# A change to a kernel

A Trainium2 kernel in raw Bass. Each change is traced through the code before it is run; then its result is given, and at the end why.

## The inputs

From the reference program:

~~~python
kernel_name = 'mk_sandwich_d4_jaxref_r4_fef1c5'
~~~

The reference program's inputs, by name, type and shape:

~~~text
L0_attn_x: float32 [8, 512, 256]
L0_attn_norm1_w: float32 [256]
L0_attn_norm2_w: float32 [256]
L0_attn_conv_w: float32 [256, 4]
L0_attn_conv_b: float32 [256]
L0_attn_wq: float32 [256, 256]
L0_attn_wk: float32 [256, 256]
L0_attn_wv: float32 [256, 256]
L0_attn_wb: float32 [256, 16]
L0_attn_wa: float32 [256, 16]
L0_attn_wo: float32 [256, 256]
L0_attn_wg: float32 [256, 691]
L0_attn_wu: float32 [256, 691]
L0_attn_wd: float32 [691, 256]
L0_ffn_router_w: float32 [256, 16]
L0_ffn_wg_r: float32 [16, 256, 64]
L0_ffn_wu_r: float32 [16, 256, 64]
L0_ffn_wd_r: float32 [16, 64, 256]
L0_ffn_wg_s: float32 [2, 256, 128]
L0_ffn_wu_s: float32 [2, 256, 128]
L0_ffn_wd_s: float32 [2, 128, 256]
L1_attn_fw_in_w: float32 [1024, 256]
L1_attn_fw_conv_w: float32 [512, 1, 4]
L1_attn_fw_conv_b: float32 [512]
L1_attn_fw_xproj_w: float32 [48, 512]
L1_attn_fw_dt_w: float32 [512, 16]
L1_attn_fw_dt_b: float32 [512]
L1_attn_fw_Alog: float32 [512, 16]
L1_attn_fw_Dp: float32 [512]
L1_attn_fw_out_w: float32 [256, 512]
L1_attn_bw_in_w: float32 [1024, 256]
L1_attn_bw_conv_w: float32 [512, 1, 4]
L1_attn_bw_conv_b: float32 [512]
L1_attn_bw_xproj_w: float32 [48, 512]
L1_attn_bw_dt_w: float32 [512, 16]
L1_attn_bw_dt_b: float32 [512]
L1_attn_bw_Alog: float32 [512, 16]
L1_attn_bw_Dp: float32 [512]
L1_attn_bw_out_w: float32 [256, 512]
L1_attn_proj_w: float32 [256, 512]
L1_attn_proj_b: float32 [256]
L1_attn_ln_w: float32 [256]
L1_attn_ln_b: float32 [256]
L1_ffn_router_w: float32 [8, 256]
L1_ffn_w1: float32 [8, 512, 256]
L1_ffn_w2: float32 [8, 256, 512]
L2_attn_W_hash: float32 [256, 16]
L2_attn_W_q: float32 [256, 256]
L2_attn_b_q: float32 [256]
L2_attn_W_v: float32 [256, 256]
L2_attn_b_v: float32 [256]
L2_attn_W_o: float32 [256, 256]
L2_attn_b_o: float32 [256]
L2_ffn_CB: float32 [256, 256]
L2_ffn_SCB: float32 [256]
L2_ffn_bias: float32 [256]
L3_attn_w_attn: float32 [256, 768]
L3_attn_w_proj: float32 [256, 256]
L3_attn_decay_raw: float32 [16]
L3_ffn_w_freq_real: float32 [256, 256]
L3_ffn_w_freq_imag: float32 [256, 256]
L3_ffn_bias: float32 [256]
~~~

## The kernel

This version passes the check below. Parts that the changes do not touch are left out, as marked.

~~~python
from contextlib import ExitStack
import numpy as np
import concourse.bass as bass
from concourse import mybir
F32 = mybir.dt.float32
BF16 = mybir.dt.bfloat16
I32 = mybir.dt.int32
U32 = mybir.dt.uint32
ALU = mybir.AluOpType
ACT = mybir.ActivationFunctionType
AX = mybir.AxisListType
P = 128
BATCH, SEQ, DIM = 8, 512, 256
TPB = SEQ // P
NT = BATCH * TPB
KC = DIM // P
# ... lines 17 to 21 left out
    def mark(self, ins):
        self.n += 1
        return ins.then_inc(self.sem, 1)
# ... lines 25 to 27 left out
    def link(self, ins):
        self.mark(ins)
        self.wait()
# ... lines 31 to 52 left out
        sb = lambda name, shape, dt=F32: ctx.enter_context(nc.sbuf_tensor(name, shape, dt))
        self.X = sb("X", [P, NT, DIM])
        self.ident = sb("ident", [P, P])
        self.ident_bf = sb("ident_bf", [P, P], BF16)
# ... lines 57 to 68 left out
    chain.mark(dve.scalar_tensor_tensor(out=y, in0=t, scalar=1.5, in1=y, op0=ALU.subtract, op1=ALU.mult))
# ... lines 70 to 77 left out
def norm_stage(dve, chain, core, tiles, stage, eps=LN_EPS):
# ... lines 79 to 100 left out
        last = dve.tensor_scalar(xn[:, j, :], tiles[j], core.mv[:, j, 0:1], core.rs[:, 0, j:j + 1], ALU.subtract, ALU.mult)
# ... lines 102 to 105 left out
def back_stage(dve, chain, core, b, y, stage, y_read=None):
# ... lines 107 to 111 left out
        last = dve.tensor_scalar(core.tmp[:, j, :], y[:, j, :], core.mv[:, j, 0:1], core.rs[:, 0, j:j + 1],
                                 ALU.subtract, ALU.mult)
# ... lines 114 to 121 left out
def back(dve, chain, core, b, y, y_read=None):
# ... lines 123 to 133 left out
    core.first_loaded, core.x_loaded = (ctx.enter_context(nc.semaphore(n)) for n in ("first_loaded", "x_loaded"))
# ... lines 135 to 151 left out
def epilogue(core, out_dram, rows=range(BATCH)):
# ... lines 153 to 163 left out
    HEADS, HD = 16, 16
    QK = 2 * DIM
    with ExitStack() as ctx:
        sb = lambda n, shape, dt=F32: ctx.enter_context(nc.sbuf_tensor(f"{name}_{n}", shape, dt))
# ... lines 168 to 179 left out
        pt = ps("pt", [P, KC, SEQ])
        pq = ps("pq", [P, 2, 2, SEQ])
        loaded, consts = sem("loaded"), sem("consts")
        xn_ready, turned, xs_ready, conv_ready, xc_ready = (sem(n) for n in ("xn_ready", "turned", "xs_ready", "conv_ready", "xc_ready"))
        tile_ready, tile_read, qk_ready, sq_ready, qk_done = (sem(n) for n in ("tile_ready", "tile_read", "qk_ready", "sq_ready", "qk_done"))
        chain_dve = sem("chain_dve")
        block = sem.block()
# ... lines 187 to 199 left out
            def row(b, last=False, more=True):
                pe.wait_ge(xc_ready, b + 1)
                for j in range(TPB):
                    wait_from(pe, tile_read, 3 * (TPB * b + j - 1))
                    for half, (lo, hi) in enumerate(((0, QK), (QK, 3 * DIM + 2 * HEADS))):
                        for k in range(KC):
                            done = pe.matmul(pq[:, j % 2, half, 0:hi - lo], xc[:, k, j * P:(j + 1) * P], w[:, k, lo:hi],
                                             start=k == 0, stop=k == KC - 1)
                    done.then_inc(tile_ready, 1)
                    if j == 1 and not last:
                        turn_input(b + 1)
# ... lines 211 to 249 left out
            def row(b):
                pool.wait_ge(qk_ready, TPB * (b + 1))
                wait_from(pool, qk_done, b)
                own = qkv[:, :, 0:2 * HD, bass.ds(HEADS * b, HEADS)]
                pool.tensor_tensor(sq[:, :, :, :], own, own, ALU.mult).then_inc(sq_ready, 1)
# ... lines 255 to 300 left out
            def row(b, last=False, more=True):
                if not last:
                    convolve(b + 1)
                lengths(b)
                if more:
                    dve.wait_ge(turned, b + 2)
                    front_rms(b + 2)
                chain.restart()
# ... lines 309 to 326 left out
    HEADS, HD = 16, 16
    SPANS = SEQ // P
    GROUPS = 3 * HD // 4
# ... lines 330 to 333 left out
        sb = lambda n, shape, dt=F32: ctx.enter_context(nc.sbuf_tensor(f"{name}_{n}", shape, dt))
# ... lines 335 to 348 left out
        block = sem.block()
# ... lines 350 to 468 left out
    HEADS, HD = 16, 16
    I = wg_dram.shape[1]
# ... lines 471 to 473 left out
        sb = lambda n, shape, dt=F32: ctx.enter_context(nc.sbuf_tensor(f"{name}_{n}", shape, dt))
# ... lines 475 to 478 left out
        oT = sb("oT", [P, KC, SEQ])
# ... lines 480 to 483 left out
        wo, wg, wu = sb("wo", [P, KC, DIM]), sb("wg", [P, KC, I]), sb("wu", [P, KC, I])
        wd, nw = sb("wd", [P, NB, DIM]), sb("nw", [P, KC])
        sq = sb("sq", [P, TPB])
        pt = ps("pt", [P, KC, SEQ])
        pgu = ps("pgu", [P, 2, 2, SEQ])
        py = ps("py", [P, TPB, DIM])
        loaded = sem("loaded")
        os_ready, o_sent, oT_ready, mix_ready, hn_ready, hn_sent, hnT_ready = (
            sem(n) for n in ("os_ready", "o_sent", "oT_ready", "mix_ready", "hn_ready", "hn_sent", "hnT_ready"))
        gu_ready, silu_ready, mid_ready, y_ready, y_read, chain_dve = (
            sem(n) for n in ("gu_ready", "silu_ready", "mid_ready", "y_ready", "y_read", "chain_dve"))
        block = sem.block()
# ... lines 496 to 504 left out
        LOADS = 16 * (4 + NB)
        @block.gpsimd
        def _(pool):
            def row(b):
                wait_from(pool, o_sent, b)
                pool.tensor_copy(os[:, :, :].rearrange("p j (h e) -> p j h e", e=HD),
                                 o[:, :, :, bass.ds(HEADS * b, HEADS)].rearrange("p j e h -> p j h e")).then_inc(os_ready, 1)
# ... lines 512 to 576 left out
            def row(b, p, first=False, last=False, more=True):
                for m in range(NB):
                    act.wait_ge(gu_ready, NB * b + m + 1)
                    wait_from(act, mid_ready, NB * b + m - 1)
                    act.activation(act_g[0:sizes[m], m % 2, :], pgu[0:sizes[m], m % 2, 0, :], ACT.Silu).then_inc(silu_ready, 1)
                    if m == AT_OUTPUTS and not last:
                        copy_outputs(b + 1)
                    if m == AT_NORMALISED and not last:
                        copy_normalised(b + 1, 1 - p)
# ... lines 586 to 654 left out
def wait_from(eng, sem, value):
    if not isinstance(value, int) or value > 0:
        eng.wait_ge(sem, value)
# ... lines 658 to 662 left out
    AT_TURN, AT_LOGITS, AT_WEIGHTS = 3, 5, 7
    name = "moe0"
    with ExitStack() as ctx:
        sb = lambda n, shape, dt=F32: ctx.enter_context(nc.sbuf_tensor(f"{name}_{n}", shape, dt))
# ... lines 667 to 675 left out
        prob = sb("prob", [P, TPB, E])
        total = sb("total", [P, 4, TPB])
        best = sb("best", [P, TPB, 8])
        at = sb("at", [P, TPB, 8], U32)
# ... lines 680 to 689 left out
        py = ps("py", [P, TPB, DIM])
        router_loaded, loaded, consts = sem("router_loaded"), sem("loaded"), sem("consts")
        xn_ready, turned, xT_ready = sem("xn_ready"), sem("turned"), sem("xT_ready")
# ... lines 693 to 696 left out
        block = sem.block()
# ... lines 698 to 786 left out
            def row(b, p, first=False, last=False, more=True):
                for m in range(NB):
                    act.wait_ge(gu_ready, NB * b + m + 1)
                    wait_from(act, h_ready, NB * b + m - 1)
                    act.activation(act_g[:, m % 2, :], pgu[:, m % 2, 0, :], ACT.Silu).then_inc(silu_ready, 1)
                    if last:
                        continue
                    if 0 <= m - AT_TURN < KC:
                        copy_input(b + 1, 1 - p, m - AT_TURN)
                    if m == AT_LOGITS + 1:
                        exps(b + 1)
                    if m == AT_WEIGHTS:
                        copy_weights(b + 1, 1 - p)
# ... lines 800 to 862 left out
def mamba_direction(core, name, flipped, c_dram, part_dram, w, proj_dram, post=None):
# ... lines 864 to 866 left out
    R = w["dt_w"].shape[0]
# ... lines 868 to 873 left out
    RING = 4
# ... lines 875 to 883 left out
        sb = lambda n, shape, dt=F32: ctx.enter_context(nc.sbuf_tensor(f"{name}_{n}", shape, dt))
# ... lines 885 to 890 left out
        pick = sb("pick", [P, N, P], BF16)
# ... lines 892 to 907 left out
        py = ps("py", [P, 2, SEQ])
        pw = ps("pw", [P, 2, SEQ])
        loaded, late_loaded, consts = sem("loaded"), sem("late_loaded"), sem("consts")
# ... lines 911 to 919 left out
        block = sem.block()
        LOADS, LATE_LOADS = 16 * 6, 16 * (4 + (3 if post else 0))
# ... lines 922 to 943 left out
            def row(b):
                sp.wait_ge(c_stored, 16 * (b + 1))
                for s in range(STEPS):
                    q = s % NQ
                    wait_from(sp, hc_ready, STEPS * b + s - RING + 1)
                    sp.dma_start(Cs[:, s % RING, :, :], c_dram[b % 2, Q * q:Q * q + Q, :].rearrange("(a n) t -> a (n t)", a=1)
                                 .broadcast_to([P, Q * SEQ])).then_inc(c_loaded[s % RING], 16)
                    if s == 18 and b + 1 < BATCH:
                        store_c(b + 1)
                    if s == 6 and post and b > 0:
                        fetch(b - 1)
                    if s == 26 and not post and b > 0:
                        store(b - 1)
# ... lines 957 to 1168 left out
            def row(b, p, first=False, last=False, more=True):
                for s in range(STEPS):
                    if s + AHEAD < STEPS:
                        decay(b, p, s + AHEAD)
                    elif not last:
                        decay(b + 1, 1 - p, s + AHEAD - STEPS)
                    if s == ACT_AT["xT"] and not first:
                        tail(b - 1, 1 - p, last)
                    if not last:
                        head(b + 1, 1 - p, s)
                chain.restart()
# ... lines 1180 to 1270 left out
            def normalise(b, stage):
                if stage == 0:
                    wait_from(dve, turned, b)
                    wait_from(dve, proj_ready, 2 * (b - 2))
                front_stage(dve, chain, core, b, xn, xn_ready, stage)
# ... lines 1276 to 1368 left out
def rows_in_pairs(eng, row):
    row(0, 0, first=True)
    with eng.Fori(0, (BATCH - 4) // 2) as pair:
        row(pair * 2 + 1, 1)
        row(pair * 2 + 2, 0)
    row(BATCH - 3, 1)
    row(BATCH - 2, 0, more=False)
    row(BATCH - 1, 1, last=True, more=False)
# ... lines 1377 to 1380 left out
    part = nc.dram_tensor("part", (P, NT, DIM), F32, kind="Internal").ap()
    mamba_direction(core, "fw", False, c_rows[0], part, fw, proj_w[0:DIM, :])
    mamba_direction(core, "bw", True, c_rows[1], part, bw, proj_w[DIM:2 * DIM, :], (proj_b, ln_w, ln_b))
def expert_mlp_layer(core, router_dram, w1_dram, w2_dram):
    nc = core.nc
    E, _, H = w1_dram.shape
    HC = H // P
    UP = E * HC
    AT_TURN, AT_LOGITS = 3, 4
    name = "moe1"
    with ExitStack() as ctx:
        sb = lambda n, shape, dt=F32: ctx.enter_context(nc.sbuf_tensor(f"{name}_{n}", shape, dt))
        ps = lambda n, shape: ctx.enter_context(nc.psum_tensor(f"{name}_{n}", shape, F32))
# ... lines 1394 to 1401 left out
        at = sb("at", [P, TPB, 8], U32)
# ... lines 1403 to 1410 left out
        pt = ps("pt", [P, KC, SEQ])
        ph = ps("ph", [P, 2, SEQ])
        py = ps("py", [P, 2, TPB, DIM])
        loaded, consts = sem("loaded"), sem("consts")
        w_loaded = [sem(f"w_loaded{e}") for e in range(2)]
        xn_ready, turned, xT_ready = sem("xn_ready"), sem("turned"), sem("xT_ready")
        logits_ready, gap_ready, exps_ready = sem("logits_ready"), sem("gap_ready"), sem("exps_ready")
        up_ready, h_ready, y_ready, y_read, chain_dve = sem("up_ready"), sem("h_ready"), sem("y_ready"), sem("y_read"), sem("chain_dve")
        block = sem.block()
# ... lines 1420 to 1488 left out
            def row(b, p, first=False, last=False, more=True):
                for e in range(E):
                    wait_from(act, y_ready, E * b + e - 1)
                    for c in range(HC):
                        act.wait_ge(up_ready, UP * b + HC * e + c + 1)
                        act.activation(hT[:, e % 2, c, :], ph[:, c % 2, :], ACT.Gelu).then_inc(h_ready, 1)
                    if e == AT_TURN and not last:
                        copy_input(b + 1, 1 - p)
                    if e == AT_LOGITS + 1 and not last:
                        exp_gap(b + 1)
# ... lines 1499 to 1502 left out
        def _(dve):
# ... lines 1504 to 1518 left out
            def weigh(b, p):
                dve.wait_ge(exps_ready, b + 1)
                chain.link(dve.tensor_scalar(gap[:, 2, :], gap[:, 1, :], 1.0, None, ALU.add))
                chain.link(dve.reciprocal(share[:, 0, :], gap[:, 2, :]))
                chain.link(dve.tensor_tensor(share[:, 1, :], gap[:, 1, :], share[:, 0, :], ALU.mult))
                for i, to in enumerate((gate[:, p], second)):
                    for j in range(TPB):
                        chain.mark(dve.tensor_scalar(to[:, j, :], number[:, :], atf[:, j, i:i + 1], share[:, i, j:j + 1],
                                                     ALU.is_equal, ALU.mult))
                chain.wait()
                chain.link(dve.tensor_tensor(gate[:, p, :, :], gate[:, p, :, :], second[:, :, :], ALU.add))
            def row(b, p, first=False, last=False, more=True):
                for e in range(E):
                    dve.wait_ge(y_ready, E * b + e + 1)
                    for j in range(TPB):
# ... lines 1534 to 1536 left out
                        else:
                            ins = dve.scalar_tensor_tensor(out=acc[:, j, :], in0=py[:, e % 2, j, :], scalar=g, in1=acc[:, j, :],
# ... lines 1539 to 1552 left out
def bucket_attention_layer(core, hash_dram, wq_dram, bq_dram, wv_dram, bv_dram, wo_dram, bo_dram, limits_dram):
    nc = core.nc
    name = "lsh"
    HEADS, HD = 8, 32
    SPAN = P // HEADS
    BIG = 1e30
    SCALE = float(np.float32(1.0) / np.sqrt(HD).astype(np.float32))
    UNITS = HEADS * TPB
# ... lines 1561 to 1565 left out
    AT_BACK, AT_FRONT, AT_HOT = 25, 5, UNITS - 1
    def compared_by(slot):
        return min(UNITS, slot + min(slot, 2))
    def rounds_of(first=False, last=False, more=True, tail=False):
# ... lines 1570 to 1583 left out
        kind, part = ROUNDS[SLOT_OF_ROUND.index(slot)]
        present = rounds_of(first, last, more, tail)
        if (kind, part) not in present:
# ... lines 1587 to 1598 left out
    with ExitStack() as ctx:
        sb = lambda n, shape, dt=F32: ctx.enter_context(nc.sbuf_tensor(f"{name}_{n}", shape, dt))
        ps = lambda n, shape: ctx.enter_context(nc.psum_tensor(f"{name}_{n}", shape, F32))
        wh, wq, wv, wo = sb("wh", [P, KC, 2 * HEADS]), sb("wq", [P, KC, DIM]), sb("wv", [P, KC, DIM]), sb("wo", [P, KC, DIM])
# ... lines 1603 to 1609 left out
        stack = sb("stack", [P, 2, 2, HEADS, SEQ], BF16)
# ... lines 1611 to 1616 left out
        before = sb("before", [P, 2, SEQ], BF16)
# ... lines 1618 to 1622 left out
        top = sb("top", [P, 4, 2])
        prob = sb("prob", [P, 4, SEQ])
        probT = sb("probT", [P, 2, TPB, P])
        total, recip = sb("total", [P, 2, TPB, HEADS]), sb("recip", [P, TPB, HEADS])
        o, oT = sb("o", [P, TPB, DIM]), sb("oT", [P, KC, SEQ])
        y = core.tmp
        ranks, spare = ps("ranks", [P, SEQ]), ps("spare", [P, SEQ])
        pscore = ps("pscore", [P, 2, SEQ])
        pturn, pout = ps("pturn", [P, 2, TPB, P]), ps("pout", [P, TPB, DIM])
# ... lines 1632 to 1638 left out
        parts_dram = nc.dram_tensor("lsh_query_parts", (3, HEADS, HD, SEQ), BF16, kind="Internal").ap()
        LOADS = 16 * 8
        CONSTS = 3 + HEADS
        block = sem.block()
# ... lines 1643 to 1710 left out
        def _(pe):
            def long_step(kind, part, p, step):
                if kind == "q":
                    return pe.matmul(spare[:, :], wq[:, step, part * P:(part + 1) * P], xT[:, p, step, :], start=step == 0, stop=step == 1)
                at = (2 * part + step) * P
# ... lines 1716 to 1760 left out
            def scores(b, p, n):
# ... lines 1762 to 1769 left out
                own = slice(i * P, (i + 1) * P)
# ... lines 1771 to 1779 left out
            def weigh(b, p, n):
                h, i = n // TPB, n % TPB
                pe.wait_ge(s.copied, UNITS * b + n + 1)
                if n in (0, 2):
                    wait_from(pe, s.o_ready, 2 * (b - 1) + n // 2 + 1)
                for j in range(TPB):
                    last = pe.matmul(pout[:, i, h * HD:(h + 1) * HD], probT[:, n % 2, j, :], v[:, p, j, h * HD:(h + 1) * HD],
                                     start=j == 0, stop=j == TPB - 1)
                last.then_inc(s.pv_ready, 1)
            def row(b, p, first=False, last=False, more=True, tail=False):
                for n in range(UNITS if not tail else SLOTS_IN_TAIL):
                    old = lambda lag: (b, p, n - lag) if n >= lag else (b - 1, 1 - p, n - lag + UNITS)
                    if not tail:
                        scores(b, p, n)
                    if (n >= 3 or not first) and not (tail and n >= 3):
                        at, _, unit = old(3)
# ... lines 1796 to 1816 left out
        def _(act):
# ... lines 1818 to 1831 left out
            def exps(b, p, n):
# ... lines 1833 to 1835 left out
                act.activation(prob[:, n % 4, :], pscore[:, n % 2, :], ACT.Exp, bias=top[:, n % 4, 1:2], scale=SCALE,
                               accum_out=total[:, p, i, h:h + 1]).then_inc(s.exp_ready, 1)
# ... lines 1838 to 1841 left out
            def row(b, p, first=False, last=False, more=True, tail=False):
                for n in range(UNITS if not tail else SLOTS_IN_TAIL + 1):
                    if not tail:
                        exps(b, p, n)
                    if (n >= 3 or not first) and not (tail and n >= 3):
                        copy_turned(*((b, n - 3) if n >= 3 else (b - 1, n - 3 + UNITS)))
                    for which in rounds_in(n - 1, b, p, first, last, more, tail):
                        take_spare(*which)
# ... lines 1850 to 1854 left out
        def _(dve):
# ... lines 1856 to 1872 left out
            def compare(b, p, n):
                h, j = n // TPB, n % TPB
                own, edge = angle[:, p, j, h:h + 1], (j + 1) * P
# ... lines 1876 to 1891 left out
            def largest(b, n):
                dve.wait_ge(s.score_ready, UNITS * b + n + 1)
                chain.link(dve.reduce_max(top[:, n % 4, 0:1], pscore[:, n % 2, :], AX.X))
                dve.tensor_scalar(top[:, n % 4, 1:2], top[:, n % 4, 0:1], -SCALE, None, ALU.mult).then_inc(s.top_ready, 1)
            def divide(b, p):
                dve.wait_ge(s.pv_ready, UNITS * (b + 1))
# ... lines 1898 to 1922 left out
            dve.wait_ge(s.loaded, LOADS)
            dve.wait_ge(s.consts, CONSTS)
            for number, (kind, part, b) in enumerate(ROUNDS_AHEAD):
                take_spare(number, kind, part, b, b)
                if (kind, b) == ("hash", 0):
                    front(dve, chain, core, 1, xn, s.xn_ready)
            for n in range(UNITS):
                compare(0, 0, n)
            heat(0, 0)
            chain.restart()
            rows_in_pairs(dve, row)
            row(BATCH, 0, tail=True)
def decay_attention_layer(core, wqk_dram, wv_dram, wo_dram, decay_dram, log_dist_dram, pick_dram):
# ... lines 1936 to 1958 stand in the diff
        stack = sb("stack", [P, 2, HEADS, SEQ], BF16)
# ... lines 1960 to 1992 stand in the diff
                    sp.dma_start(parts_dram[part].rearrange("(c h) d t -> (h d) c t", c=QKC), parts[:, part, :, :]
                                 ).then_inc(s.parts_stored, 16)
                sp.wait_ge(s.parts_stored, 48 * (b + 1))
                for half, done in enumerate((s.early_loaded, s.late_loaded)):
                    wait_from(sp, s.score_ready, UNITS * b - (UNITS // 2 if half == 0 else 0))
                    heads = slice(half * HEADS // 2, (half + 1) * HEADS // 2)
                    for side in range(2):
                        for row, part in enumerate(SIDES[side]):
                            src = parts_dram[part, side * HEADS:(side + 1) * HEADS][heads]
                            sp.dma_start(stack[row * HD:(row + 1) * HD, side, heads, :], src.rearrange("h d t -> d h t")).then_inc(done, 16)
        @block.gpsimd
        def _(pool):
# ... lines 2005 to 2016 stand in the diff
                    wait_from(pool, s.parts_stored, 48 * b)
                    pool.tensor_copy(parts[:, 1, c, :], rest[:, c % 2, :]).then_inc(s.parts_mid, 1)
                    pool.wait_ge(s.parts_mid, QKC * b + c + 1)
                    pool.tensor_tensor(parts[:, 2, c, :], rest[:, c % 2, :], parts[:, 1, c, :], ALU.subtract).then_inc(s.parts_ready, 1)
# ... lines 2021 to 2070 stand in the diff
                if j == TPB - 1:
                    last.then_inc(s.v_sent, 1)
# ... lines 2073 to 2079 stand in the diff
                    pe.wait_ge(s.xT_ready, b + 1)
                if c >= 2 and k == 0:
                    pe.wait_ge(s.rest_ready, QKC * b + c - 1)
                last = pe.matmul(pt[:, c % 2, :], wqk[:, k, c * P:(c + 1) * P], xT[:, k, :], start=k == 0, stop=k == KC - 1)
                if k == KC - 1:
                    last.then_inc(s.qk_ready, 1)
            def slot(b, p, n, first=False, last=False, tail=False):
                old = lambda lag: (b, n - lag) if n >= lag else (b - 1, n - lag + UNITS)
                if not tail:
                    scores(b, n)
                if n >= 3 and not tail or n < 3 and not first:
                    turn(*old(3))
                if n == 2 and not first:
                    turn_sums(b - 1, GROUPS - 1)
# ... lines 2094 to 2110 stand in the diff
                    queries_keys(b + 1, (n - AT_QK) // KC, (n - AT_QK) % KC)
                if not last and AT_V <= n < AT_V + TPB:
                    values(b + 1, n - AT_V)
            turn_input(0)
            pe.wait_ge(s.loaded, LOADS)
# ... lines 2116 to 2126 stand in the diff
            rows_in_pairs(pe, row)
            for n in range(AT_TAKE):
                slot(BATCH, 0, n, tail=True)
        @block.scalar
        def _(act):
            chain = Chain(act, s.chain_act)
            def copy_input(b):
                act.wait_ge(s.turned, b + 1)
                wait_from(act, s.v_sent, b)
                act.activation(xT[:, :, :], pt[:, :, :], ACT.Copy).then_inc(s.xT_ready, 1)
            def high_parts(b, c):
                act.wait_ge(s.qk_ready, QKC * b + c + 1)
# ... lines 2139 to 2167 stand in the diff
                    exps(b, n)
                if n >= 3 and not tail or n < 3 and not first:
                    copy_turned(*old(3))
                if n == 2 and not first:
                    copy_sums(b - 1, GROUPS - 1)
                if n == 4 and not first:
# ... lines 2174 to 2183 stand in the diff
                    high_parts(b + 1, (n - AT_QK) // KC - 1)
                if not last and n == AT_V + TPB - 1:
                    copy_values(b + 1, 1 - p)
            copy_input(0)
            act.wait_ge(s.loaded, LOADS)
# ... lines 2189 to 2197 stand in the diff
                    slot(b, p, n, first, last)
            rows_in_pairs(act, row)
            for n in range(AT_TAKE):
                slot(BATCH, 0, n, tail=True)
        @block.vector
        def _(dve):
# ... lines 2204 to 2251 stand in the diff
                    invert_sums(b - 1, GROUPS - 1)
                if n == 8 and not first:
                    normalise(b - 1, GROUPS - 1)
                if AT_TAKE < n <= AT_TAKE + NORM_STAGES and not first:
# ... lines 2256 to 2265 stand in the diff
                    rests(b + 1, (n - AT_QK) // KC - 1)
# ... lines 2267 to 2273 stand in the diff
                chain.restart()
            rows_in_pairs(dve, row)
            for n in range(AT_TAKE + NORM_STAGES + 1):
                slot(BATCH, 0, n, tail=True)
            chain.wait()
def linear_layer(core, name, w_dram, scale_dram, bias_dram, dft=None, out_dram=None):
    nc = core.nc
    with ExitStack() as ctx:
        sb = lambda n, shape, dt=F32: ctx.enter_context(nc.sbuf_tensor(f"{name}_{n}", shape, dt))
        sem = Signals(nc, ctx, name)
        xn = sb("xn", [P, TPB, DIM])
        xT = sb("xT", [P, KC, SEQ])
        w = sb("w", [P, KC, DIM])
        bias = sb("bias", [P, DIM])
        scale = sb("scale", [P, DIM])
# ... lines 2289 to 2293 left out
        pt = ctx.enter_context(nc.psum_tensor(f"{name}_pt", [P, KC, SEQ], F32))
        py = ctx.enter_context(nc.psum_tensor(f"{name}_py", [P, TPB, DIM], F32))
        loaded, w_ready, w_acc = sem("loaded"), sem("w_ready"), sem("w_acc")
        xn_ready, turned, xT_ready, y_ready, y_read = (sem(n) for n in ("xn_ready", "turned", "xT_ready", "y_ready", "y_read"))
# ... lines 2298 to 2300 left out
        block = sem.block()
        @block.sync
        def _(sp):
            sp.dma_start(bias[:, :], row_of(bias_dram).broadcast_to([P, DIM])).then_inc(loaded, 16)
# ... lines 2305 to 2308 left out
            else:
                sp.dma_start(w[:, :, :], w_dram.rearrange("(k p) n -> p k n", p=P)).then_inc(loaded, 16)
                sp.dma_start(scale[:, :], row_of(scale_dram).broadcast_to([P, DIM])).then_inc(loaded, 16)
# ... lines 2312 to 2340 left out
            def row(b):
                pe.wait_ge(xn_ready, b + 1)
                transposes(pe, core, xn, pt, turned)
                pe.wait_ge(xT_ready, b + 1)
                if not (isinstance(b, int) and b == 0):
                    pe.wait_ge(y_read, b)
                for j in range(TPB):
                    for k in range(KC):
                        last = pe.matmul(py[:, j, :], xT[:, k, j * P:(j + 1) * P], w[:, k, :], start=k == 0, stop=k == KC - 1)
                last.then_inc(y_ready, 1)
# ... lines 2351 to 2363 left out
        def _(dve):
# ... lines 2365 to 2374 left out
            def row(b, last):
# ... lines 2376 to 2383 left out
                src = py if dft else y
                dve.tensor_tensor(y[:, :, :], src[:, :, :], bias[:, :].unsqueeze(1).broadcast_to([P, TPB, DIM]),
                                  ALU.add).then_inc(y_read, 1)
# ... lines 2387 to 2394 left out
        core = Core(nc, ctx)
# ... lines 2396 to 2412 left out
    return np.concatenate(flat, axis=1)
def shape_constants():
# ... lines 2415 to 2420 left out
    limits[:, 0:2] = 1e9
    for p in range(P):
        if p % 16 < 8:
            limits[p, 0:2] = 64 * (p % 16), 64 * (p % 16) + 64
        limits[p, 2 + p // 16 % 2] = 1e30
    distance = np.arange(P)[:, None] + (SEQ - P) - np.arange(SEQ)[None, :]
# ... lines 2427 to 2433 stand in the diff
    a = {"x": v["L0_attn_x"]}
    for n in ("conv_w", "conv_b", "norm1_w", "norm2_w", "wo", "wg", "wu", "wd"):
        a["l0a_" + n] = v["L0_attn_" + n]
    a["l0a_wqkvba"] = np.concatenate([v["L0_attn_" + n] for n in ("wq", "wk", "wv", "wb", "wa")], axis=1)
    a["l0f_router"] = v["L0_ffn_router_w"]
    a["l0f_wg"] = side_by_side(v["L0_ffn_wg_r"], v["L0_ffn_wg_s"])
# ... lines 2440 to 2477 left out
~~~

## The check

Each version is built for the chip and then run in the instruction-level simulator with its race detector on. The run must end, and the outputs must be finite and agree with the reference within bounds. A version can fail by a data race, a semaphore race, a deadlock, NaN or inf, wrong values, a read of memory that it has not written, or a refusal by the build. The simulator fills memory that was never written with NaN and refuses most reads of bytes that still belong to an earlier tile.

## Change 1, to the kernel above

~~~diff
--- before.py
+++ after.py
@@ -1936,23 +1936,28 @@
     nc = core.nc
     name = "causal"
     HEADS, HD, ROOM = 16, 16, 32
-    GROUPS = HEADS * ROOM // P
+    GROUPS, QUADS = 2, P // ROOM
+    PER_GROUP = HEADS // GROUPS
     SIDES = ((0, 0, 1, 1, 0, 2, 1, 2), (0, 1, 0, 1, 2, 0, 2, 1))
     QKC = 2 * DIM // P
-    BIG = 1e30
+    BIG, LARGEST = 1e30, 3e38
     UNITS = HEADS * TPB
-    AT_Y, AT_TAKE, AT_FRONT, AT_TURN, AT_QK, AT_V = 9, 17, 25, 38, 40, 53
-    scale_of = lambda chunk: 0.25 if chunk < DIM // P else 1.0
+    BLOCKS = UNITS // QUADS
+    RING = 3
+    AT_SUMS, AT_NORMAL, AT_Y, AT_TAKE, AT_FRONT, AT_TURN, AT_QK, AT_V = 33, 40, 9, 14, 25, 41, 43, 54
+    def unit(n):
+        block, r = n // QUADS, n % QUADS
+        return block // (2 * TPB) * PER_GROUP + 2 * r + block // TPB % 2, block % TPB
+    scale_of = lambda chunk: -0.25 if chunk < DIM // P else 1.0
     with ExitStack() as ctx:
         sb = lambda n, shape, dt=F32: ctx.enter_context(nc.sbuf_tensor(f"{name}_{n}", shape, dt))
         ps = lambda n, shape: ctx.enter_context(nc.psum_tensor(f"{name}_{n}", shape, F32))
-        wqk, wv, wo = sb("wqk", [P, KC, 2 * DIM]), sb("wv", [P, KC, DIM]), sb("wo", [P, GROUPS, DIM])
+        wqk, wv, wo = sb("wqk", [P, KC, 2 * DIM]), sb("wv", [P, KC, DIM]), sb("wo", [P, KC, DIM])
         log_dist = sb("log_dist", [P, SEQ])
         soft = sb("soft", [P, 5, HEADS])
         far = sb("far", [P, HEADS, SEQ])
-        pick = sb("pick", [4, P])
+        pick = sb("pick", [PER_GROUP, P])
         after = sb("after", [P, P])
-        after_bf = sb("after_bf", [P, P], BF16)
         xn, xT = sb("xn", [P, TPB, DIM]), sb("xT", [P, KC, SEQ])
         rest = sb("rest", [P, 2, SEQ])
         parts = sb("parts", [P, 3, QKC, SEQ], BF16)
@@ -1960,33 +1965,29 @@
         v = sb("v", [P, 2, TPB, HEADS, ROOM])
         top = sb("top", [P, 4])
         prob = sb("prob", [P, 4, SEQ])
-        probT = sb("probT", [P, 4, TPB, SEQ])
+        probT = sb("probT", [P, RING, QUADS, TPB, P])
         total = sb("total", [P, 2, TPB, HEADS])
-        recipT = sb("recipT", [4, SEQ])
+        recipT = sb("recipT", [PER_GROUP, SEQ])
         recip = sb("recip", [P, SEQ])
         oT = sb("oT", [P, GROUPS, SEQ])
         y = core.tmp
         pt, pscore = ps("pt", [P, 2, SEQ]), ps("pscore", [P, 2, SEQ])
         pturn, pout = ps("pturn", [P, 2, TPB, P]), ps("pout", [P, 2, SEQ])
-        names = ("loaded wo_loaded consts far_ready xn_ready turned xT_ready qk_ready high_ready rest_ready parts_mid parts_ready parts_stored early_loaded "
-                 "late_loaded score_ready top_ready exp_ready prob_ready turned_p copied pv_ready sums_ready recipT_sent recipT_ready "
+        names = ("loaded consts soft_sent soft_ready logs_ready far_ready xn_ready turned xT_ready qk_ready high_ready rest_ready parts_mid parts_ready parts_stored early_loaded "
+                 "late_loaded score_ready top_ready exp_ready turned_p copied pv_ready sums_ready recipT_sent recipT_ready "
                  "recip_sent recip_ready oT_ready y_ready y_taken v_sent v_ready chain_dve chain_act").split()
         sem = Signals(nc, ctx, name)
         s = type("Semaphores", (), {n: sem(n) for n in names})
         parts_dram = nc.dram_tensor("qk_parts", (3, 2 * HEADS, HD, SEQ), BF16, kind="Internal").ap()
-        LOADS = 16 * 5
+        LOADS = 16 * 6
         block = sem.block()
         @block.sync
         def _(sp):
-            for dst, src in ((wqk, wqk_dram), (wv, wv_dram)):
+            for dst, src in ((wqk, wqk_dram), (wv, wv_dram), (wo, wo_dram)):
                 sp.dma_start(dst[:, :, :], src.rearrange("(k p) n -> p k n", p=P)).then_inc(s.loaded, 16)
             sp.dma_start(log_dist[:, :], log_dist_dram).then_inc(s.loaded, 16)
             sp.dma_start(soft[:, 0, :], row_of(decay_dram).broadcast_to([P, HEADS])).then_inc(s.loaded, 16)
             sp.dma_start(pick[:, :], pick_dram).then_inc(s.loaded, 16)
-            sp.wait_ge(s.consts, 4)
-            for h in range(HEADS):
-                at = h % 4 * ROOM
-                sp.dma_start(wo[at:at + HD, h // 4, :], wo_dram[h * HD:(h + 1) * HD, :]).then_inc(s.wo_loaded, 16)
             for b in range(BATCH):
                 sp.wait_ge(s.parts_ready, QKC * (b + 1))
                 for part in range(3):
@@ -2005,12 +2006,12 @@
             pool.memset(after[:, :], 0.0).then_inc(s.consts, 1)
             pool.memset(v[:, :, :, :, :], 0.0).then_inc(s.consts, 1)
             pool.wait_ge(s.consts, 2)
-            pool.memset(v[:, :, :, :, HD:HD + 1], 1.0).then_inc(s.consts, 1)
-            pool.memset(wo[:, :, :], 0.0).then_inc(s.consts, 1)
-            pool.affine_select(out=after[:, :], in_=after[:, :], compare_op=ALU.is_ge, fill=-BIG, base=0,
+            pool.affine_select(out=after[:, :], in_=after[:, :], compare_op=ALU.is_ge, fill=BIG, base=0,
                                pattern=[[-1, P]], channel_multiplier=1).then_inc(s.consts, 1)
-            pool.wait_ge(s.consts, 5)
-            pool.tensor_copy(after_bf[:, :], after[:, :]).then_inc(s.consts, 1)
+            pool.wait_ge(s.consts, 3)
+            pool.wait_ge(s.logs_ready, HEADS)
+            edge = far[:, :, SEQ - P:]
+            pool.tensor_tensor(edge, edge, after[:, :].unsqueeze(1).broadcast_to([P, HEADS, P]), ALU.add).then_inc(s.far_ready, 1)
             for b in range(BATCH):
                 for c in range(QKC):
                     pool.wait_ge(s.rest_ready, QKC * b + c + 1)
@@ -2021,50 +2022,54 @@
         @block.tensor
         def _(pe):
             def scores(b, n):
-                h, i = n // TPB, n % TPB
+                h, i = unit(n)
                 width = (i + 1) * P
                 if n == 0:
                     pe.wait_ge(s.early_loaded, 16 * 16 * (b + 1))
                 if n == UNITS // 2:
                     pe.wait_ge(s.late_loaded, 16 * 16 * (b + 1))
-                wait_from(pe, s.exp_ready, UNITS * b + n - 1)
-                pe.matmul(pscore[:, n % 2, 0:width], stack[:, 0, h, i * P:width], stack[:, 1, h, 0:width], start=True, stop=True)
-                pe.matmul(pscore[:, n % 2, i * P:width], core.ident_bf[:, :], after_bf[:, :], start=False, stop=True,
-                          skip_group_check=True).then_inc(s.score_ready, 1)
+                wait_from(pe, s.top_ready, UNITS * b + n - 1)
+                pe.matmul(pscore[:, n % 2, 0:width], stack[:, 0, h, i * P:width], stack[:, 1, h, 0:width], start=True, stop=True
+                          ).then_inc(s.score_ready, 1)
             def turn(b, n):
-                pe.wait_ge(s.prob_ready, UNITS * b + n + 1)
+                pe.wait_ge(s.exp_ready, UNITS * b + n + 1)
                 wait_from(pe, s.copied, UNITS * b + n - 1)
-                for j in range(n % TPB + 1):
+                for j in range(unit(n)[1] + 1):
                     last = pe.transpose(pturn[:, n % 2, j, :], prob[:, n % 4, j * P:(j + 1) * P], core.ident[:, :])
                 last.then_inc(s.turned_p, 1)
-            def weigh(b, p, h, j):
+            def weigh(b, p, block, j):
+                g, e, i = block // (2 * TPB), block // TPB % 2, block % TPB
+                if j > i:
+                    return
                 if j == 0:
-                    pe.wait_ge(s.copied, UNITS * b + TPB * (h + 1))
-                if h == 0 and j == 0:
+                    pe.wait_ge(s.copied, UNITS * b + QUADS * (block + 1))
+                if block == 0 and j == 0:
                     pe.wait_ge(s.v_ready, b + 1)
-                g, at = h // 4, h % 4 * ROOM
-                if h % 4 == 0 and j == 0:
+                if block % (2 * TPB) == 0 and j == 0:
                     wait_from(pe, s.oT_ready, GROUPS * b + g - 1)
-                last = pe.matmul(pout[at:at + ROOM, g % 2, j * P:], v[:, p, j, h, :], probT[:, h % 4, j, j * P:],
-                                 start=j == 0, stop=True, skip_group_check=True)
-                if j == TPB - 1:
+                for r in range(QUADS):
+                    last = pe.matmul(pout[r * ROOM:(r + 1) * ROOM, g, i * P:(i + 1) * P], v[:, p, j, g * PER_GROUP + 2 * r + e, :],
+                                     probT[:, block % RING, r, j, :], start=e == 0 and j == 0, stop=e == 1 and j == i, skip_group_check=True)
+                if j == i:
                     last.then_inc(s.pv_ready, 1)
             def turn_sums(b, g):
                 pe.wait_ge(s.sums_ready, GROUPS * b + g + 1)
                 for i in range(TPB):
-                    last = pe.transpose(pt[0:4, 0, i * P:(i + 1) * P], total[:, 1, i, 4 * g:4 * g + 4], core.ident[:, :])
+                    last = pe.transpose(pt[0:PER_GROUP, 0, i * P:(i + 1) * P], total[:, 1, i, PER_GROUP * g:PER_GROUP * (g + 1)], core.ident[:, :])
                 last.then_inc(s.recipT_sent, 1)
             def spread_sums(b, g):
                 pe.wait_ge(s.recipT_ready, GROUPS * b + g + 1)
                 pe.matmul(pt[:, 1, :], pick[:, :], recipT[:, :], start=True, stop=True).then_inc(s.recip_sent, 1)
-            def project_out(b, j, half):
+            def project_out(b, j):
                 pe.wait_ge(s.oT_ready, GROUPS * (b + 1))
-                for g in range(GROUPS // 2 * half, GROUPS // 2 * (half + 1)):
+                for g in range(GROUPS):
                     last = pe.matmul(pt[:, j // 2, j % 2 * DIM:(j % 2 + 1) * DIM], oT[:, g, j * P:(j + 1) * P], wo[:, g, :],
                                      start=g == 0, stop=g == GROUPS - 1)
-                if j == TPB - 1 and half == 1:
+                if j == TPB - 1:
                     last.then_inc(s.y_ready, 1)
             def values(b, j):
+                if j == 0:
+                    pe.wait_ge(s.rest_ready, QKC * (b + 1))
                 for k in range(KC):
                     last = pe.matmul(pt[:, j // 2, j % 2 * DIM:(j % 2 + 1) * DIM], xT[:, k, j * P:(j + 1) * P], wv[:, k, :],
                                      start=k == 0, stop=k == KC - 1)
@@ -2073,7 +2078,7 @@
             def turn_input(b):
                 pe.wait_ge(s.xn_ready, b + 1)
                 if not isinstance(b, int) or b > 0:
-                    pe.wait_ge(s.recip_ready, GROUPS * (b - 1) + 2)
+                    pe.wait_ge(s.recip_ready, GROUPS * (b - 1) + 1)
                 transposes(pe, core, xn, pt, s.turned)
             def queries_keys(b, c, k):
                 if c == 0 and k == 0:
@@ -2094,17 +2099,17 @@
                 if n == 3 and not first:
                     spread_sums(b - 1, GROUPS - 1)
                 if n < 8 and not first:
-                    weigh(b - 1, 1 - p, HEADS - 2 + n // TPB, n % TPB)
-                if AT_Y <= n < AT_Y + 2 * TPB and not first:
-                    project_out(b - 1, (n - AT_Y) // 2, (n - AT_Y) % 2)
+                    weigh(b - 1, 1 - p, BLOCKS - 2 + n // QUADS, n % QUADS)
+                if AT_Y <= n < AT_Y + TPB and not first:
+                    project_out(b - 1, n - AT_Y)
                 if tail:
                     return
                 if n >= 8:
-                    weigh(b, p, (n - 8) // TPB, n % TPB)
-                if n >= 18 and (n - 18) % 16 == 0:
-                    turn_sums(b, (n - 18) // 16)
-                if n >= 19 and (n - 19) % 16 == 0:
-                    spread_sums(b, (n - 19) // 16)
+                    weigh(b, p, (n - 8) // QUADS, n % QUADS)
+                if n == AT_SUMS + 1:
+                    turn_sums(b, 0)
+                if n == AT_SUMS + 2:
+                    spread_sums(b, 0)
                 if not last and n == AT_TURN:
                     turn_input(b + 1)
                 if not last and AT_QK <= n < AT_QK + KC * QKC:
@@ -2116,11 +2121,8 @@
             for c in range(QKC):
                 for k in range(KC):
                     queries_keys(0, c, k)
-            pe.wait_ge(s.rest_ready, QKC)
             for j in range(TPB):
                 values(0, j)
-            pe.wait_ge(s.consts, 6)
-            pe.wait_ge(s.wo_loaded, 16 * HEADS)
             def row(b, p, first=False, last=False, more=True):
                 for n in range(UNITS):
                     slot(b, p, n, first, last)
@@ -2139,29 +2141,32 @@
                 wait_from(act, s.parts_stored, 48 * b)
                 act.activation(parts[:, 0, c, :], pt[:, c % 2, :], ACT.Copy, scale=scale_of(c)).then_inc(s.high_ready, 1)
             def exps(b, n):
-                width = (n % TPB + 1) * P
+                h, i = unit(n)
+                part = prob[:, n % 4, 0:(i + 1) * P]
                 act.wait_ge(s.top_ready, UNITS * b + n + 1)
-                wait_from(act, s.turned_p, UNITS * b + n - 3)
-                act.activation(prob[:, n % 4, 0:width], pscore[:, n % 2, 0:width], ACT.Exp,
-                               bias=top[:, n % 4:n % 4 + 1]).then_inc(s.exp_ready, 1)
+                act.activation(part, part, ACT.Exp, bias=top[:, n % 4:n % 4 + 1], scale=-1.0, accum_out=total[:, 0, i, h:h + 1]
+                               ).then_inc(s.exp_ready, 1)
             def copy_turned(b, n):
-                h, i = n // TPB, n % TPB
+                block, r, i = n // QUADS, n % QUADS, unit(n)[1]
                 act.wait_ge(s.turned_p, UNITS * b + n + 1)
-                if i == 0:
-                    wait_from(act, s.pv_ready, HEADS * b + h - 3)
-                act.activation(probT[:, h % 4, 0:i + 1, i * P:(i + 1) * P], pturn[:, n % 2, 0:i + 1, :], ACT.Copy).then_inc(s.copied, 1)
+                if r == 0:
+                    wait_from(act, s.pv_ready, BLOCKS * b + block - RING + 1)
+                act.activation(probT[:, block % RING, r, 0:i + 1, :], pturn[:, n % 2, 0:i + 1, :], ACT.Copy).then_inc(s.copied, 1)
             def copy_sums(b, g):
                 act.wait_ge(s.recipT_sent, GROUPS * b + g + 1)
-                act.activation(recipT[:, :], pt[0:4, 0, :], ACT.Copy).then_inc(s.recipT_ready, 1)
+                act.activation(recipT[:, :], pt[0:PER_GROUP, 0, :], ACT.Copy).then_inc(s.recipT_ready, 1)
             def copy_spread(b, g):
                 act.wait_ge(s.recip_sent, GROUPS * b + g + 1)
                 wait_from(act, s.oT_ready, GROUPS * b + g)
                 act.activation(recip[:, :], pt[:, 1, :], ACT.Copy).then_inc(s.recip_ready, 1)
             def copy_values(b, p):
                 act.wait_ge(s.v_sent, b + 1)
-                wait_from(act, s.pv_ready, HEADS * (b - 1))
-                act.activation(v[:, p, :, :, 0:HD], pt[:, :, :].rearrange("p a (j h e) -> p (a j) h e", j=2, e=HD), ACT.Copy
-                               ).then_inc(s.v_ready, 1)
+                wait_from(act, s.pv_ready, BLOCKS * (b - 1))
+                dst = v[:, p, :, :, :].rearrange("p t (q two) r -> p t q two r", two=2)
+                src = pt[:, :, :].rearrange("p a (j q two e) -> p (a j) q two e", j=2, two=2, e=HD)
+                for e in range(2):
+                    last = act.activation(dst[:, :, :, e, e * HD:(e + 1) * HD], src[:, :, :, e, :], ACT.Copy)
+                last.then_inc(s.v_ready, 1)
             def slot(b, p, n, first=False, last=False, tail=False):
                 old = lambda lag: (b, n - lag) if n >= lag else (b - 1, n - lag + UNITS)
                 if not tail:
@@ -2174,10 +2179,10 @@
                     copy_spread(b - 1, GROUPS - 1)
                 if tail:
                     return
-                if n >= 18 and (n - 18) % 16 == 0:
-                    copy_sums(b, (n - 18) // 16)
-                if n >= 20 and (n - 20) % 16 == 0:
-                    copy_spread(b, (n - 20) // 16)
+                if n == AT_SUMS + 1:
+                    copy_sums(b, 0)
+                if n == AT_SUMS + 3:
+                    copy_spread(b, 0)
                 if not last and n == AT_TURN:
                     copy_input(b + 1)
                 if not last and AT_QK < n <= AT_QK + KC * QKC and (n - AT_QK) % KC == 0:
@@ -2189,9 +2194,13 @@
             chain.link(act.activation(soft[:, 1, :], soft[:, 0, :], ACT.Abs))
             chain.link(act.activation(soft[:, 2, :], soft[:, 1, :], ACT.Exp, scale=-1.0))
             chain.link(act.activation(soft[:, 3, :], soft[:, 2, :], ACT.Identity, bias=1.0))
-            act.activation(soft[:, 4, :], soft[:, 3, :], ACT.Ln).then_inc(s.far_ready, 1)
+            act.activation(soft[:, 4, :], soft[:, 3, :], ACT.Ln).then_inc(s.soft_sent, 1)
+            act.wait_ge(s.soft_ready, 1)
+            for h in range(HEADS):
+                act.activation(far[:, h, :], log_dist[:, :], ACT.Ln, bias=1.0, scale=soft[:, 0, h:h + 1]).then_inc(s.logs_ready, 1)
             for c in range(QKC):
                 high_parts(0, c)
+            act.wait_ge(s.consts, 2)
             copy_values(0, 0)
             def row(b, p, first=False, last=False, more=True):
                 for n in range(UNITS):
@@ -2204,48 +2213,42 @@
             chain = Chain(dve, s.chain_dve)
             front(dve, chain, core, 0, xn, s.xn_ready)
             dve.wait_ge(s.loaded, LOADS)
-            dve.wait_ge(s.far_ready, 1)
+            dve.wait_ge(s.soft_sent, 1)
             chain.link(dve.scalar_tensor_tensor(out=soft[:, 3, :], in0=soft[:, 3, :], scalar=1.0, in1=soft[:, 2, :],
                                                 op0=ALU.subtract, op1=ALU.subtract))
             chain.link(dve.tensor_tensor(soft[:, 4, :], soft[:, 4, :], soft[:, 3, :], ALU.subtract))
-            chain.link(dve.scalar_tensor_tensor(out=soft[:, 0, :], in0=soft[:, 0, :], scalar=0.0, in1=soft[:, 4, :],
-                                                op0=ALU.max, op1=ALU.add))
-            for h in range(HEADS):
-                chain.mark(dve.tensor_scalar(far[:, h, :], log_dist[:, :], soft[:, 0, h:h + 1], 1.0, ALU.mult, ALU.add))
+            dve.scalar_tensor_tensor(out=soft[:, 0, :], in0=soft[:, 0, :], scalar=0.0, in1=soft[:, 4, :],
+                                     op0=ALU.max, op1=ALU.add).then_inc(s.soft_ready, 1)
             def rests(b, c):
                 dve.wait_ge(s.high_ready, QKC * b + c + 1)
                 wait_from(dve, s.parts_ready, QKC * b + c - 1)
                 dve.scalar_tensor_tensor(out=rest[:, c % 2, :], in0=pt[:, c % 2, :], scalar=scale_of(c), in1=parts[:, 0, c, :],
                                          op0=ALU.mult, op1=ALU.subtract).then_inc(s.rest_ready, 1)
-            def largest(b, n):
-                width = (n % TPB + 1) * P
+            def decayed(b, n):
+                h, i = unit(n)
+                width = (i + 1) * P
                 dve.wait_ge(s.score_ready, UNITS * b + n + 1)
-                dve.reduce_max(top[:, n % 4:n % 4 + 1], pscore[:, n % 2, 0:width], AX.X, negate=True).then_inc(s.top_ready, 1)
-            def decayed(b, n):
-                h, i = n // TPB, n % TPB
-                dve.wait_ge(s.exp_ready, UNITS * b + n + 1)
-                part = prob[:, n % 4, 0:(i + 1) * P]
-                dve.scalar_tensor_tensor(out=part, in0=part, scalar=1.0, in1=far[:, h, (TPB - 1 - i) * P:],
-                                         op0=ALU.mult, op1=ALU.mult, accum_out=total[:, 0, i, h:h + 1]).then_inc(s.prob_ready, 1)
+                wait_from(dve, s.turned_p, UNITS * b + n - 3)
+                dve.tensor_tensor_reduce(out=prob[:, n % 4, 0:width], in0=far[:, h, SEQ - width:], in1=pscore[:, n % 2, 0:width],
+                                         scale=1.0, scalar=LARGEST, op0=ALU.add, op1=ALU.min,
+                                         accum_out=top[:, n % 4:n % 4 + 1]).then_inc(s.top_ready, 1)
             def invert_sums(b, g):
-                dve.wait_ge(s.prob_ready, UNITS * b + 16 * (g + 1))
-                dve.reciprocal(total[:, 1, :, 4 * g:4 * g + 4], total[:, 0, :, 4 * g:4 * g + 4]).then_inc(s.sums_ready, 1)
+                dve.wait_ge(s.exp_ready, UNITS * b + UNITS // GROUPS * (g + 1))
+                own = slice(PER_GROUP * g, PER_GROUP * (g + 1))
+                dve.reciprocal(total[:, 1, :, own], total[:, 0, :, own]).then_inc(s.sums_ready, 1)
             def normalise(b, g):
                 dve.wait_ge(s.recip_ready, GROUPS * b + g + 1)
-                dve.wait_ge(s.pv_ready, HEADS * b + 4 * (g + 1))
+                dve.wait_ge(s.pv_ready, BLOCKS * b + 2 * TPB * (g + 1))
                 if g == 0:
                     wait_from(dve, s.y_ready, b)
-                dve.tensor_tensor(oT[:, g, :], pout[:, g % 2, :], recip[:, :], ALU.mult).then_inc(s.oT_ready, 1)
+                dve.tensor_tensor(oT[:, g, :], pout[:, g, :], recip[:, :], ALU.mult).then_inc(s.oT_ready, 1)
             def take_y(b):
                 dve.wait_ge(s.y_ready, b + 1)
                 dve.tensor_copy(y[:, :, :], pt[:, :, :].rearrange("p a (j n) -> p (a j) n", j=2)).then_inc(s.y_taken, 1)
                 dve.wait_ge(s.y_taken, b + 1)
             def slot(b, p, n, first=False, last=False, tail=False):
-                old = lambda lag: (b, n - lag) if n >= lag else (b - 1, n - lag + UNITS)
                 if not tail:
-                    largest(b, n)
-                if n >= 1 and not tail or n < 1 and not first:
-                    decayed(*old(1))
+                    decayed(b, n)
                 if n == AT_TAKE and not first:
                     take_y(b - 1)
                 if n == 1 and not first:
@@ -2256,10 +2259,10 @@
                     back_stage(dve, chain, core, b - 1, y, n - AT_TAKE - 1)
                 if tail:
                     return
-                if n >= 17 and (n - 17) % 16 == 0:
-                    invert_sums(b, (n - 17) // 16)
-                if n >= 24 and (n - 24) % 16 == 0:
-                    normalise(b, (n - 24) // 16)
+                if n == AT_SUMS:
+                    invert_sums(b, 0)
+                if n == AT_NORMAL:
+                    normalise(b, 0)
                 if not last and AT_FRONT <= n < AT_FRONT + NORM_STAGES:
                     front_stage(dve, chain, core, b + 1, xn, s.xn_ready, n - AT_FRONT)
                 if not last and AT_QK < n <= AT_QK + KC * QKC and (n - AT_QK) % KC == 0:
@@ -2267,7 +2270,7 @@
             for c in range(QKC):
                 rests(0, c)
             chain.wait()
-            chain.link(dve.reciprocal(far[:, :, :], far[:, :, :]))
+            dve.wait_ge(s.far_ready, 1)
             def row(b, p, first=False, last=False, more=True):
                 for n in range(UNITS):
                     slot(b, p, n, first, last)
@@ -2427,7 +2430,7 @@
     n = np.arange(DIM)
     turn = 2 * np.pi * (np.outer(n, n) % DIM) / DIM
     return {"l0f_spread": spread, "l2a_limits": limits,
-            "l3a_pick": np.kron(np.eye(4), np.ones((1, 32))).astype(np.float32),
+            "l3a_pick": np.kron(np.eye(8), np.ones((1, 16))).astype(np.float32),
             "l3a_log_dist": np.log1p(np.maximum(distance, 0)).astype(np.float32),
             "l3f_cos": np.cos(turn).astype(np.float32), "l3f_sin": np.sin(turn).astype(np.float32)}
 def laid_out(v):
~~~

### Trace

1. Hunks in order.
   - Constants: GROUPS 2, QUADS 4, PER_GROUP 8, BLOCKS 16, RING 3, `unit(n)`, query scale -0.25, new slot numbers.
   - Buffers: `wo` [P,KC,DIM], `pick` [8,P], `probT` [P,3,4,4,P], `recipT` [8,SEQ]. `after_bf` goes.
   - Semaphores: `soft_sent`, `soft_ready`, `logs_ready` added; `wo_loaded`, `prob_ready` removed; LOADS becomes 16*6.
   - sync: `wo` is loaded whole.
   - gpsimd: mask fill is +BIG, added into the last 128 columns of `far`.
   - tensor: `scores` is one matmul; `turn`, `weigh`, the sums, `project_out` and `values` are renumbered.
   - scalar: `exps` works in place in `prob`, with an accumulator; ring copies; `copy_values` in two halves; `far` logs.
   - vector: `decayed` is a `tensor_tensor_reduce` from PSUM; inverse and normalise run per group of 8 heads.
   - Host: `pick` is eye(8) by ones(16).

2. Loads and space. wqk, wv, wo, log_dist, soft, pick are six loads, matching 16*6. `probT` shrinks from 4*4*512*4 = 32768 bytes to 3*4*4*128*4 = 24576 per partition. No growth matters.

3. Setup chain. ACT increments `soft_sent`. DVE waits for it, writes `soft[:, 0, :]` and increments `soft_ready`. ACT then writes `far` with 16 `logs_ready`. Pool waits for consts 3 and for `logs_ready` 16, adds the mask and increments `far_ready`. DVE waits for that before its first row. DVE reaches `soft_ready` without needing `high_ready`, so no cycle forms. The `v` memset is the second consts increment, and `act.wait_ge(s.consts, 2)` stands before `copy_values(0, 0)`. The remaining halves of each 32-wide `v` row hold memset zeros. Closed.

4. Sign and mask. `decayed` forms z = far - score with its minimum in `top`; `exps` computes exp(-z + min). Masked entries hold about 1e30, so the result is exp(-1e30) = 0. `far[:, h, SEQ - width:]` equals the old start (TPB-1-i)*P. The one PSUM input of this VectorE instruction is within the limit of one. No NaN arises.

5. Unit order. n=0..3 gives heads 0,2,4,6 with i=0; n=16 gives head 1, i=0; n=31 gives head 7, i=3; n=32 gives head 8; n=63 gives head 15, i=3. The first 32 units use heads 0..7, so the `early_loaded` and `late_loaded` halves and the sync waits on `score_ready` still fit.

6. `pscore` and `prob` reuse. `scores` waits for `top_ready` n-1, which covers reader n-2 of the same bank. `decayed` waits for `turned_p` n-3, so unit n-4 has been turned out of `prob[:, n % 4]`. That turn followed `exp_ready`, so `top` is free too. Could `total` be overwritten early? Group 0 is inverted in DVE slot 33 and group 1 in slot 1 of the next row. The next row's `exps` on those heads wait for `top_ready` values DVE posts later. Closed.

7. `probT` ring. Block k is first copied in ACT slot 4k+3, waiting for `pv_ready` 16b+k-2, hence block k-3. PE issues that block in slots 4k-4 to 4k-1. `weigh` of block 0 in slot 8 needs copied 4, given by ACT slot 6. No deadlock and no early overwrite.

8. `pt` sharing. Sums of group 0: DVE slot 33, PE 34, ACT 34, PE 35, ACT 36. `turn_input(b+1)` in slot 41 waits for `recip_ready` 2b+1, that copy. Projections fill QK slots 43..50, the last `rests` is in slot 51, and `values` in slot 54 waits for `rest_ready` 4(b+2). `copy_values` in ACT slot 57 precedes exp number 64(b+1), on which the next `turn_sums` depends through `sums_ready`. Output projection slots 9..12 wait for `oT_ready`; `take_y` in slot 14 precedes slot 33. Closed.

9. Normalise. Group 0 waits for `pv_ready` 16b+8, posted by block 7 in PE slot 39, before DVE slot 40. Group 1 needs 16b+16, from PE slot 7 of the next row, before slot 8. The bank read is not the bank being written: `weigh` of block 0 waits for `oT_ready` 2b-1, of block 8 for 2b. Output row r*32+e*16+d is channel (2r+e)*16+d of the group, which matches plain `wo` and `pick`.

10. Accumulation in `pout`. Two heads now share a quadrant: the even head (e=0) in rows 0..15 and the odd head (e=1) in rows 16..31, with zero `v` columns in the other half. The two must add. The line is
    `pout[r * ROOM:(r + 1) * ROOM, g, i * P:(i + 1) * P]` with `start=e == 0 and j == 0`.
    The old matmul started once per head over all 512 columns; the new one starts once for every i. Does a start for columns of i=1 affect those of i=0? The PSUM page of the Trainium skill says a first matmul clears the written bits of the whole 2 KiB bank on the quadrants it writes, not only of its own columns. `pout[:, g]` is 512 fp32, exactly one bank.

11. By hand for b=0, g=0, r=0.
    - Block 0 (e=0, i=0, j=0) starts: bits set on columns 0..127.
    - Block 1 (i=1) j=0 starts: all bits of the bank in quadrant 0 are cleared, then columns 128..255 are set; j=1 adds correctly.
    - Block 2 (i=2) and block 3 (i=3) do the same. After block 3 only columns 384..511 have bits.
    - Block 4 (e=1, i=0, j=0), start False: columns 0..127 have clear bits, so the product overwrites. Its rows 0..15 come from zero `v` columns, and head 0's finished sum becomes 0.
    - Blocks 5 and 6: j=0 overwrites columns 128..383 likewise, later j adds. Block 7 finds bits set and adds properly.

    The data of i=0 survives each clear, but the later matmul without start does not add to it.

12. Does anything rescue the even heads? `normalise` reads `pout` only after block 7, through `pv_ready` 16b+8, so the partial sums are not taken earlier. `skip_group_check=True` changes no flag. The same loss occurs for r=1..3, for g=1, and in every row.

13. Size of the effect. All eight even heads yield exact zeros for the first 384 of 512 positions in every batch row. `project_out` and `take_y` carry that into this layer's output. The numbers stay finite: the reciprocals use `total`, filled by `exps` and not by `pout`.

14. Forecast. Ordering, ring counts, loads, mask and layout all close. The one fault is certain on every schedule: repeated starts in one bank and quadrant clear the bits that the odd heads' accumulation needs. No race, hang or NaN precedes it in the printed lines. The run should end with finite but wrong values.

Verdict before the run: it gives wrong values (chance of passing: 7 in 100).

### Result

The version failed with a data race.

~~~text
RaceCondition: Single-core race (core 0)
READ(causal_probT) without proper synchronization with prior op WRITE(causal_probT) which is Activation instruction #3018, but this READ is only synchronized with Activation instructions through #3016.
Prior Instruction I-42958 : ACT Activation wait:S[causal_pv_ready]>=R[Activation_tmp_42955] out=[dt.float32@causal_probT_set:[[6144, 128], [1, 128]]] in=[dt.float32@causal_pturn_set:[[1024, 128], [1, 128]], 0, 1, 0] func=ActivationFunctionType.Copy  update:S[causal_copied]++1
Current Instruction I-39047 :  PE Matmult wait:S[causal_copied]>=R[PE_tmp_39009] out=[dt.float32@causal_pout_set+896:[[1024, 32], [1, 128]]] in=[dt.float32@causal_probT_set:[[6144, 128], [1, 128]], dt.float32@causal_v_set+288:[[4096, 128], [1, 32]]] start_tensor_calc=False stop_tensor_calc=False tile_size=(128, 32) tile_position=(0, 0) 
~~~

## Trying a fix

Activation #3018 writes `probT` slot 0. The PE read writes `pout` at 896 = 512 + 3*128 and reads `v` at 288 = 9*32: head 9, block 15, `j` 0, also slot 0 because 15 % 3 = 0. Sixteen blocks are no multiple of `RING` 3, so the next row's block 0 overwrites block 15. Its wait, `pv_ready` 16b-2, covers only the previous row's block 13; step 7 missed the wrap. Waiting for 16b would deadlock: PE posts it in slot 7, but its slot 5 needs that copy. `RING` 4 divides 16 and makes the existing wait cover the slot's last reader.

Steps 10 and 11 hold a second fault. Visiting both heads of one `i` consecutively finishes those columns before another start clears their bits.

~~~diff
--- before.py
+++ after.py
@@ -1944,9 +1944,9 @@
     UNITS = HEADS * TPB
     BLOCKS = UNITS // QUADS
-    RING = 3
+    RING = 4
     AT_SUMS, AT_NORMAL, AT_Y, AT_TAKE, AT_FRONT, AT_TURN, AT_QK, AT_V = 33, 40, 9, 14, 25, 41, 43, 54
     def unit(n):
         block, r = n // QUADS, n % QUADS
-        return block // (2 * TPB) * PER_GROUP + 2 * r + block // TPB % 2, block % TPB
+        return block // (2 * TPB) * PER_GROUP + 2 * r + block % 2, block // 2 % TPB
     scale_of = lambda chunk: -0.25 if chunk < DIM // P else 1.0
     with ExitStack() as ctx:
@@ -2039,5 +2039,5 @@
                 last.then_inc(s.turned_p, 1)
             def weigh(b, p, block, j):
-                g, e, i = block // (2 * TPB), block // TPB % 2, block % TPB
+                g, e, i = block // (2 * TPB), block % 2, block // 2 % TPB
                 if j > i:
                     return
~~~

Block 0 now reuses the slot of block 12 of the previous row, which `pv_ready` 16b-3 covers. `probT` returns to 32768 bytes per partition, its size in the passing kernel. The new order keeps heads 0 to 7 in the first 32 units and every count unchanged; each column range starts at its even head and ends at its odd head. A numerical fault in the new score path could still show, but a pass is likely. Chance of passing: 85 in 100.

The patched version passed the check.

The run confirms that the race is gone and that the patched version's values pass; it was not run on a chip. The ring edit cures the race: four slots make the unchanged wait name the slot's last reader. It gives up the smaller `probT`. The two order edits went in together with it, so no run proves that they were needed.

## Why change 1 failed

The rule is that a wait protects a reused slot only if it reaches the slot's last reader. With a wait that trails by exactly the ring's size, indexing by a per-row counter meets this across rows only where the row's count is a multiple of the ring. Before the change `h % 4` divided 16 heads evenly, with `h - 3` to match.

The fault is real on a chip too: the Trainium skill's architecture page says engines synchronise only through semaphores, so PE can read the next row's weights.

The trace in hindsight. Step 7 went wrong: "waiting for `pv_ready` 16b+k-2, hence block k-3." That is the right semaphore count, but it was assumed that block k-3 is the one in the ring slot being overwritten. Computing 13 % 3, 15 % 3 and 0 % 3 at the row crossing would have shown otherwise, and all the lines are printed. Only k=0 fails: k=1 reuses block 13's slot and k=2 block 14's, both covered.

Step 7's "no early overwrite" and step 14's claim that ordering and ring counts close are false for the same reason. So is step 14's "The one fault". Its "No race, hang or NaN precedes it in the printed lines" misleads: the overwrite of step 11 first falls in row 0, before the first row crossing, but the race lies in the printed lines, and the run ended there instead of with the wrong values of the forecast and the verdict.

The fault of steps 10 to 13 follows from the code and the PSUM page's zero-region rule. The patched version keeps the start flag but finishes both heads of one `i` before the next start in the same bank and quadrant. No run shows that fault alone.

To carry over. When a ring indexed by a per-row counter gets a size that does not divide the row's count, compute at the row crossing which item holds the slot and compare it with the item the wait covers.
